# A change to a kernel

A Trainium2 kernel in raw Bass. Each change is traced through the code before it is run; then its result is given, and at the end why.

## The inputs

From the reference program:

~~~python
kernel_name = 'mk_rec_standalone_d1_rec_r8_f9ca40'
~~~

The reference program's inputs, by name, type and shape:

~~~text
r_user_idx: int32 [512]
r_context_idx: int32 [512, 3]
L0_rec_edge_index: int32 [2, 200000]
L0_rec_user_emb: float32 [12500, 32]
L0_rec_service_emb: float32 [6250, 32]
L0_rec_W1: float32 [32, 32]
L0_rec_b1: float32 [32]
L0_rec_W2: float32 [32, 32]
L0_rec_b2: float32 [32]
L0_rec_fc_W: float32 [128, 6250]
L0_rec_fc_b: float32 [6250]
~~~

## The kernel

This version passes the check below. Parts that the changes do not touch are left out, as marked.

~~~python
import concourse.bass as bass
from concourse import mybir
from contextlib import ExitStack
F32 = mybir.dt.float32
F16 = mybir.dt.float16
BF16 = mybir.dt.bfloat16
FP8 = mybir.dt.float8e4
I32 = mybir.dt.int32
I16 = mybir.dt.int16
U8 = mybir.dt.uint8
U16 = mybir.dt.uint16
ALU = mybir.AluOpType
ACT = mybir.ActivationFunctionType
AX = mybir.AxisListType
P = 128
D = 32
D3 = 3 * D
N = 6250
NH = -(-N // P)
# ... lines 20 to 23 left out
EC = E // P
ET = E - EC * P
USED = EC + 1
JH = -(-USED // P)
T = JH * P
BATCH = 512
# ... lines 30 to 32 left out
BANK = 512
PLO = 7
LEVELS = 16
SUBC = 1 << (LEVELS - PLO)
NS = -(-T // SUBC)
NQ2 = NS // 2
GUARD = 1 << 29
# ... lines 40 to 51 stand in the diff
SLOTS = 3
RD = 6
# ... lines 54 to 60 stand in the diff
OH_HALF = 2 * OH_SIDE
TURN_AT = 9
# ... lines 63 to 78 left out
def batch_cols(n):
    return n * BCOL, (n + 1) * BCOL if n < NBATCH - 1 else USED
# ... lines 81 to 93 left out
    return sum(pairs_of(k) for k in range(g))
def gcn_kernel(nc, user_idx, context_idx, edge_index, user_emb, service_emb,
# ... lines 96 to 107 left out
    with ctx:
        def sem(name):
            return ctx.enter_context(nc.semaphore(name))
        def sb(name, shape, dt):
            return ctx.enter_context(nc.sbuf_tensor(name, shape, dt))
        diff = sb("diff", [P, P], F32)
# ... lines 114 to 125 stand in the diff
        sign = sb("sign", [P, PLO], F32)
        half2 = sb("half2", [P, 2], F32)
# ... lines 128 to 131 left out
        high_key = sb("high_key", [P, NH], F32)
        key_step = sb("key_step", [P, NH], F32)
# ... lines 134 to 140 stand in the diff
        W2b = sb("W2b", [P, P], F32)
        bias = sb("bias", [P, 2, D], F32)
        deg = sb("deg", [P, NH], F32)
        dis = sb("dis", [P, NH], F32)
# ... lines 145 to 150 stand in the diff
        window = sb("window", [P, NQ2, NH], I32)
        flags = sb("flags", [P, 4], F32)
# ... lines 153 to 159 stand in the diff
        uidx = sb("uidx", [P, BB], I32)
        cidx = sb("cidx", [P, BB, CTX], I32)
        idx_f = sb("idx_f", [P, BB * (CTX + 1)], F32)
        neg_f = sb("neg_f", [P, BB * (CTX + 1)], F32)
# ... lines 164 to 170 stand in the diff
        ADJ0 = 2 * OH_HALF
        adj_at = [ADJ0 + k * SLOT_BYTES for k in range(SLOTS)] + [0, SLOT_BYTES]
# ... lines 173 to 176 left out
        NT = NH * GC
# ... lines 178 to 181 left out
        code = at(o, NT * 4, I32)
# ... lines 183 to 193 left out
        gath = at(o, RD * 2 * P * 4, F32).rearrange("p (k q t) -> p k q t", k=RD, q=NQ2)
        o += RD * 2 * P * 4
# ... lines 196 to 239 stand in the diff
            return wide(k).rearrange("p (h f) -> p h f", f=D)
        g_lo, g_hi, g_src = wide(0), wide(1), wide(2).bitcast(I32)
# ... lines 242 to 260 left out
        psY = ctx.enter_context(nc.psum_tensor("psY", [P, BANK], F32))
        psX = ctx.enter_context(nc.psum_tensor("psX", [P, BANK], F32))
        ps = [pp[k // 2][:, k % 2 * BANK:(k % 2 + 1) * BANK] for k in range(4)]
        bank = lambda n: pp[n % 6 // 2][:, n % 2 * BANK:(n % 2 + 1) * BANK]
        psT = psX[:, 200:200 + P]
# ... lines 266 to 273 stand in the diff
        clipped, masked, picked, fields, made1, hot_ready = map(sem, ("clipped", "masked", "picked", "fields", "made1", "hot_ready"))
        filled, evicted, y_done, y_set, x_set, x_turned, x_copied, z_done, x_done = map(sem, ("filled", "evicted", "y_done", "y_set", "x_set", "x_turned", "x_copied", "z_done", "x_done"))
        blocks_zero, octal_set, w1_turned, w1_copied, w1_done, w1_set = map(sem, ("blocks_zero", "octal_set", "w1_turned", "w1_copied", "w1_done", "w1_set"))
        spilled = [sem(f"spilled{k}") for k in range(SLOTS)]
        loaded = [sem(f"loaded{k}") for k in range(5)]
        y2_done, y2_read, table_ready = map(sem, ("y2_done", "y2_read", "table_ready"))
        table_out = [sem(f"table_out{k}") for k in range(4)]
        rows_in = [sem(f"rows_in{b}") for b in range(BB)]
        feat_T, feat_copied, fc_mm, fc_read = map(sem, ("feat_T", "feat_copied", "fc_mm", "fc_read"))
        stored = [sem(f"stored{k}") for k in range(4)]
        g_edges, g_set, g_parted, g_x_ready, g_table, g_staged, g_stage_free = map(sem, ("g_edges", "g_set", "g_parted", "g_x_ready", "g_table", "g_staged", "g_stage_free"))
        g_slot_free, g_spread_ready, g_mm, g_summed, g_x_set, g_turned, g_added, g_turn, g_wide = map(sem, ("g_slot_free", "g_spread_ready", "g_mm", "g_summed", "g_x_set", "g_turned", "g_added", "g_turn", "g_wide"))
        g_copied, g_z, g_chain = map(sem, ("g_copied", "g_z", "g_chain"))
        g_rows_in = [sem(f"g_rows_in{k}") for k in range(U)]
        def walk(on_stage, on_turn):
            stages = turns = 0
# ... lines 290 to 299 left out
        sorted_rows = keys[len(PLAN) % 2]
        rows = sorted_rows.rearrange("p (j t) -> p j t", t=P)
# ... lines 302 to 335 stand in the diff
        KEPT = [g % SLOTS for g in ORDER[:3]] + [3, 4]
        place2 = [KEPT[i % 5] for i in range(NG)]
# ... lines 338 to 340 left out
        def write_out(eng, mine):
            out_v = out.rearrange("(p b) n -> p b n", b=BB)
            for n in range(mine, BB * len(OUT_W), 2):
                b, j = divmod(n, len(OUT_W))
                eng.wait_ge(fc_read, b * len(NCH) + sum(1 for c, w in NCH if c < OUT_AT[j] + OUT_W[j]))
# ... lines 346 to 348 left out
        def _(sp):
            sp.dma_start(dst_i[:, 0:EC], edge_index[1, 0:EC * P].rearrange("(p t) -> p t", p=P)).then_inc(edges_in, 16)
# ... lines 351 to 353 left out
            sp.dma_start(X0[:, 0:FULL, :], service_emb[0:FULL * P, :].rearrange("(h l) f -> l h f", l=P)).then_inc(nodes_in, 16)
            sp.dma_start(X0[0:TAIL, FULL, :], service_emb[FULL * P:N, :]).then_inc(nodes_in, 16)
            sp.wait_ge(blocks_zero, 1)
            for k in range(GC):
                sp.dma_start(W1b[k * D:(k + 1) * D, k * D:(k + 1) * D], W1).then_inc(weights_in, 16)
                sp.dma_start(W2b[k * D:(k + 1) * D, k * D:(k + 1) * D], W2).then_inc(weights_in, 16)
# ... lines 360 to 410 left out
        def _(pool):
# ... lines 412 to 415 left out
            iota(chan_i[:], [[0, PLO]], 0, 1)
            iota(dch_i[:], [[1, NH]], 0, 0)
# ... lines 418 to 423 stand in the diff
                nc.gpsimd.indirect_dma_start(feat[:, b, 0:D], None, user_emb,
                    bass.IndirectOffsetOnAxis(ap=ucl[:, b:b + 1], axis=0)).then_inc(users_in, 16)
            pool.wait_ge(part_out, 3)
            pool.wait_ge(windows, 1)
# ... lines 428 to 440 left out
            with pool.If(is_bad == 1):
                pool.wait_ge(x_done, NG)
                iota(g_hi_wide, [[1, NH], [0, D]], 0, 0).then_inc(g_wide, 1)
# ... lines 444 to 459 left out
        def _(act):
            act.dma_start(src_i[:, 0:EC], edge_index[0, 0:EC * P].rearrange("(p t) -> p t", p=P)).then_inc(edges_in, 16)
            for r in range(4):
                w = min(4, NG - 4 * r)
                c = min(4 * GC, NH - 4 * GC * r) * D
                act.wait_ge(w1_turned, r + 1)
                nc.scalar.copy(X_T[:, 0:w * P], pp[2][:, 0:w * P]).then_inc(w1_copied, 1)
# ... lines 467 to 487 stand in the diff
                for q, (c, w) in enumerate(CHUNKS):
                    act.wait_ge(turned, NQ * turns + q + 1)
# ... lines 490 to 494 left out
                    else:
                        for b in range(w // P):
                            s = -1.0 if ((c // P + b) // (half // P)) % 2 else 1.0
# ... lines 498 to 503 stand in the diff
            def set_y(g):
# ... lines 505 to 508 left out
                nc.scalar.copy(y_s[:, g % 2, 0:w], psY[:, 0:w]).then_inc(y_set, 1)
            def copy_x(g):
# ... lines 511 to 514 left out
                nc.scalar.copy(x_T[0:w, :], psT[0:w, :]).then_inc(x_copied, 1)
            for g in range(NG):
# ... lines 517 to 521 left out
                for k in range(pairs_of(g)):
# ... lines 523 to 525 left out
                    nc.scalar.activation(adj8[g % SLOTS][:, n0 * P:n1 * P], pp[gp % 3][:, 0:(n1 - n0) * P],
                                         ACT.Copy, saturate=False).then_inc(evicted, 1)
# ... lines 528 to 543 left out
            with act.Else():
                for layer in range(2):
                    act.wait_ge(g_table, 16 * (layer + 1))
                    with act.Fori(0, TURNS_G) as i:
                        act.wait_ge(g_stage_free, i + (1 + layer * TURNS_G))
                        nc.scalar.copy(g_stage, g_src[:, bass.ds(i * U, U)]).then_inc(g_staged, 1)
# ... lines 550 to 553 left out
        def _(dve):
            n_chain = [0]
            def link(ins):
                n_chain[0] += 1
                ins.then_inc(chain, 1)
                dve.wait_ge(chain, n_chain[0])
            V = nc.vector
            V.memset(src_i[:, EC:T], 0)
# ... lines 562 to 573 stand in the diff
                V.tensor_scalar(bit_i[:, q:q + 1], chan_i[:, q:q + 1], q, 1, ALU.arith_shift_right, ALU.bitwise_and)
# ... lines 575 to 581 stand in the diff
            V.tensor_scalar(row_i[:, 0:1], chan_i[:, 0:1], 63, K_BLK, ALU.bitwise_and, ALU.logical_shift_left)
            V.tensor_scalar(step_i[:], dch_i[:], 23 - K_DCH, None, ALU.arith_shift_right)
            link(V.tensor_scalar(dch_i[:], dch_i[:], K_DCH, None, ALU.logical_shift_left))
            V.tensor_scalar(sign[:], bit_i[:], -2.0, 1.0, ALU.mult, ALU.add)
# ... lines 586 to 593 stand in the diff
                V.tensor_scalar(base2[:, q:q + 1], half2[:, 1:2], float(SUBC * P), float(q * 2 * SUBC * P), ALU.mult, ALU.add)
# ... lines 595 to 613 stand in the diff
            link(V.tensor_scalar(b16, src_i, P - 1, GUARD, ALU.bitwise_and, ALU.bitwise_or))
            V.tensor_tensor(k0, k0, k1, ALU.bitwise_or)
            link(V.tensor_tensor(a16, a16, b16, ALU.bitwise_or))
            link(V.tensor_tensor(key_i, k0, a16, ALU.bitwise_or))
            pad = float_of_bits(PAD_KEY)
            V.memset(key_i[ET:P, EC:EC + 1].bitcast(F32), pad)
# ... lines 620 to 670 stand in the diff
                    V.scalar_tensor_tensor(out=o_low, in0=high, scalar=-1.0, in1=low, op0=ALU.mult, op1=ALU.min)
                    return V.scalar_tensor_tensor(out=o_high, in0=high, scalar=-1.0, in1=low, op0=ALU.mult, op1=ALU.max)
                V.tensor_tensor(o_low, low, high, ALU.min)
                return V.tensor_tensor(o_high, low, high, ALU.max)
            def clamp_indices():
                dve.wait_ge(heads_in, 32)
                for lo, cnt, src, dst, size in ((0, BB, uidx[:], ucl[:], USERS), (BB, BB * CTX, cidx[:].rearrange("p b c -> p (b c)"), ccl[:], N)):
# ... lines 678 to 680 left out
                    link(V.tensor_tensor(f, f, g, ALU.add))
# ... lines 682 to 707 stand in the diff
                    link(V.tensor_tensor(step49[:], dis[:], dis[:], ALU.mult))
# ... lines 709 to 719 stand in the diff
                s, t = keys[cur], keys[1 - cur]
                dve.wait_ge(sorted_to, stages + 1)
                dve.wait_ge(moved, NQ * turns) if turns else None
# ... lines 723 to 731 left out
                if rest:
# ... lines 733 to 737 left out
                    c0, c1 = (o, o + min(rest, h) - w) if mirror or not w else (o + w, o + h)
# ... lines 739 to 741 left out
            def on_turn(step, cur, stages, turns):
# ... lines 743 to 754 stand in the diff
                    dve.wait_ge(part_out, k)
                    V.tensor_tensor(X0, X0, parts[0][:, :, k - 1, :], ALU.subtract).then_inc(rest_ready, 1)
                    dve.wait_ge(rest_ready, k + 1)
                V.tensor_copy(parts[0][:, :, k, :], X0).then_inc(part_out, 1)
# ... lines 759 to 761 left out
            def masks(d, n):
                tile = gath[:, n % RD, :, :].rearrange("p q t -> p (q t)")
                dve.wait_ge(gat[n % RD], 16 * NQ2 * (n // RD + 1))
# ... lines 765 to 768 left out
                V.tensor_scalar(mk16[:, n % MRING, :, :].rearrange("p q t -> p (q t)"), tile, low_key[:, d:d + 1], key_step[:, d:d + 1],
                                ALU.subtract, ALU.mult).then_inc(masked, 1)
# ... lines 771 to 773 left out
            def group_fields(g):
# ... lines 775 to 794 left out
                for th, qu, io, c1, c2, one in sides:
# ... lines 796 to 798 left out
                    for v in range(4):
                        ins = V.scalar_tensor_tensor(out=qu[:, v, :], in0=c2, scalar=float(v), in1=one.bitcast(F32), op0=ALU.is_equal, op1=ALU.mult)
                ins.then_inc(made1, 1)
            def one_hots(g, h):
# ... lines 803 to 808 left out
                for s in range(2):
                    ins = V.tensor_tensor(oh32[h][s][:, 0:(b - a) * 32].rearrange("p (n v w) -> p n v w", w=8, v=4),
# ... lines 811 to 887 left out
            with dve.Else():
# ... lines 889 to 906 left out
                for layer in range(2):
# ... lines 908 to 923 left out
                    for k, (c, w) in enumerate(ZC):
                        ins = V.tensor_tensor(g_y[:, c:c + w, :], ps[k][:, 0:w * D].rearrange("p (h f) -> p h f", f=D), g_x[:, c:c + w, :], ALU.add)
# ... lines 926 to 961 left out
        def _(pe):
            MM = nc.tensor.matmul
# ... lines 964 to 966 left out
            pe.wait_ge(weights_in, 16 * (2 * GC + 2))
            for r in range(4):
# ... lines 969 to 977 left out
                if r:
                    pe.wait_ge(w1_set, r)
                for j in mine:
                    w = min(GC, NH - j * GC) * D
                    ins = MM(pp[2][:, BANK + (j - 4 * r) * P:BANK + (j - 4 * r) * P + w], X_T[0:w, (j - 4 * r) * P:(j - 4 * r + 1) * P],
# ... lines 983 to 1010 stand in the diff
                for q, (c, w) in enumerate(CHUNKS):
                    if turns:
                        pe.wait_ge(moved, NQ * (turns - 1) + q + 1)
                    for b in range(w // P):
# ... lines 1015 to 1029 stand in the diff
                        if q:
                            MM(o, same_block[:], minus_T[:], start=False, stop=False)
                        ins = MM(o, row_sum[:, 2 * q:2 * q + 2, :].rearrange("p s c -> p (s c)"), above[0:NH, 0:NH], start=False, stop=True)
                    ins.then_inc(glue_out, 1)
# ... lines 1034 to 1179 left out
def kernel(**inputs):
# ... lines 1181 to 1186 left out
    for name in _INS:
        a = _np.ascontiguousarray(inputs[name])
        arrays[f"in_{name}_dram"] = a
        args.append(nc.dram_tensor(f"in_{name}_dram", a.shape, _mybir.dt.from_np(a.dtype), kind="ExternalInput").ap())
    args.append(nc.dram_tensor("out_dram", (BATCH, N), _mybir.dt.float32, kind="ExternalOutput").ap())
# ... lines 1192 to 1194 left out
~~~

## The check

Each version is built for the chip and then run in the instruction-level simulator with its race detector on. The run must end, and the outputs must be finite and agree with the reference within bounds. A version can fail by a data race, a semaphore race, a deadlock, NaN or inf, wrong values, a read of memory that it has not written, or a refusal by the build. The simulator fills memory that was never written with NaN and refuses most reads of bytes that still belong to an earlier tile.

## Change 1, to the kernel above

~~~diff
--- before.py
+++ after.py
@@ -40,12 +40,15 @@
 K_DCH, K_BLK, K_DST = 21, 15, 7
 PAD_KEY = GUARD | 63 << K_DCH | 63 << K_BLK
 MULT = 4
-BCOL = 195
+LOW, HIGH, HW, LW = 64, 100, 25, 16
+STEP_LW = 12
+BCOL = 142
 NBATCH = USED // BCOL
+BUFS = 3
 BMAX = USED - (NBATCH - 1) * BCOL
-NDMAX = BMAX // 2
-LORING = 16
-UNITS = 33
+UNITS = LW - STEP_LW + 13
+ROWS = 4 * (LW + 13)
+WORDS = STEP_LW + HW
 GC = 4
 NG = -(-NH // GC)
 PAIR = 8
@@ -54,7 +57,7 @@
 MRING = 8
 PACE = (-14, -8, -2, 4)
 LAG = 3
-TURN_X, COPY_X, LINEAR_X = 13, 14, 17
+TURN_X, COPY_X, LINEAR_X = 19, 20, 23
 ONE8 = 0x42600000
 SLOT_BYTES = NH * GC * P
 OH_SIDE = 100 * P
@@ -114,12 +117,14 @@
         ident = sb("ident", [P, P], F32)
         identb = sb("identb", [P, P], BF16)
         iota_lo = sb("iota_lo", [P, P], F32)
-        iota_half = iota_lo
         above = sb("above", [P, P], F32)
-        steps_back = sb("steps_back", [P, P], F32)
         prefix = sb("prefix", [P, P], F32)
         same_block = sb("same_block", [P, P], F32)
-        tmp_pp = sb("tmp_pp", [P, P], F32)
+        to_low = sb("to_low", [P, 2, P], F32)
+        to_block = sb("to_block", [P, 2, P], F32)
+        rows_w = sb("rows_w", [P, 4], F32)
+        neg_word = sb("neg_word", [P, HW], F32)
+        neg_place = sb("neg_place", [P, 4], F32)
         chan = sb("chan", [P, 1], F32)
         chan_i = sb("chan_i", [P, PLO], I32)
         bit_i = sb("bit_i", [P, PLO], I32)
@@ -134,7 +139,6 @@
         step_i = sb("step_i", [P, NH], I32)
         wide_i = sb("wide_i", [P, NH], I32)
         same_bf = sb("same_bf", [P, NH], BF16)
-        iota8 = sb("iota8", [P, 8, 2 * NH * GC], I16)
         octal = sb("octal", [P, 2 * NH * GC, 8], I16)
         zero_row = sb("zero_row", [1, BANK], BF16)
         W1b = sb("W1b", [P, P], F32)
@@ -145,6 +149,9 @@
         tmp49 = sb("tmp49", [P, NH], F32)
         once = sb("once", [P, NH], F32)
         step49 = sb("step49", [P, NH], F32)
+        sums_s = sb("sums_s", [P, NS * ROWS], F32)
+        column_diff = sb("column_diff", [ROWS, NS, HIGH - 2], F32)
+        next_less = sb("next_less", [P, HIGH - 2], F32)
         count_T = sb("count_T", [P, NQ2, NH], F32)
         minus_T = sb("minus_T", [P, NH], F32)
         row_sum = sb("row_sum", [NH, 2 * NQ2, 64], F32)
@@ -153,7 +160,6 @@
         flag_row = sb("flag_row", [1, P * 4], F32)
         bad = sb("bad", [1, 1], I32)
         worst = sb("worst", [1, 1], F32)
-        parts = [sb(f"parts{k}", [P, NH, 3, D], BF16) for k in range(2)]
         y_s = sb("y_s", [P, 2, GC * D3], F32)
         xs = sb("xs", [P, 2, GC, D], F32)
         x_T = sb("x_T", [P, P], F32)
@@ -164,7 +170,7 @@
         ucl = sb("ucl", [P, BB], I32)
         ccl = sb("ccl", [P, BB * CTX], I32)
         feat = sb("feat", [P, BB, P], F32)
-        ARENA = 158720
+        ARENA = 180224
         arena = sb("arena", [P, ARENA], U8)
         def at(offset, size, dt):
             return arena[:, offset:offset + size].bitcast(dt)
@@ -196,44 +202,38 @@
         mk16 = at(o, MRING * NQ2 * P * 2, U16).rearrange("p (k q t) -> p k q t", k=MRING, q=NQ2)
         mkb = at(o, MRING * NQ2 * P * 2, BF16).rearrange("p (k q t) -> p k q t", k=MRING, q=NQ2)
         o += MRING * NQ2 * P * 2
-        assert o <= ARENA
-        KEYS0 = adj_at[2]
+        PART_B = NH * 3 * D * 2
+        PARTS0 = -(-o // 64) * 64
+        parts = [at(PARTS0 + k * PART_B, PART_B, BF16).rearrange("p (h k f) -> p h k f", k=3, f=D) for k in range(2)]
+        X0_AT = ARENA - NH * D * 4
+        X0 = at(X0_AT, NH * D * 4, F32).rearrange("p (h f) -> p h f", f=D)
+        assert PARTS0 + 2 * PART_B <= X0_AT
         TB = T * 4
+        SAME0 = adj_at[2]
+        same = at(SAME0, JH * (P - MULT) * 4, F32).rearrange("p (j t) -> p j t", t=P - MULT)
+        follow = at(SAME0 + TB, JH * MULT * 4, F32).rearrange("p (j k) -> p j k", k=MULT)
+        same2 = at(SAME0 + TB + JH * MULT * 4, JH * MULT * 4, F32).rearrange("p (j k) -> p j k", k=MULT)
+        X_T = at(SAME0, BANK * 4, F32)
+        KEYS0 = -(-(SAME0 + TB + 2 * JH * MULT * 4) // 64) * 64
         keys = [at(KEYS0 + k * TB, TB, F32) for k in range(2)]
-        same = at(KEYS0 + 2 * TB, JH * (P - MULT) * 4, F32).rearrange("p (j t) -> p j t", t=P - MULT)
-        follow = at(KEYS0 + 3 * TB, JH * MULT * 4, F32).rearrange("p (j k) -> p j k", k=MULT)
-        same2 = at(KEYS0 + 3 * TB + JH * MULT * 4, JH * MULT * 4, F32).rearrange("p (j k) -> p j k", k=MULT)
-        X_T = at(KEYS0 + 2 * TB, BANK * 4, F32)
-        assert 3 * TB + 2 * JH * MULT * 4 <= SLOT_BYTES
+        FREE = KEYS0 + 2 * TB
+        assert FREE <= SAME0 + SLOT_BYTES
         dst_i, src_i, key_i = (at(k * TB, TB, I32) for k in range(3))
-        one_s, one_l, neg_lo = (at(k * TB, TB, F32) for k in (3, 4, 5))
-        one_d = key_i.bitcast(F32)
-        lo_q = at(6 * TB, TB, I32)
-        lo_16 = at(7 * TB, T * 2, I16)
-        o = 7 * TB + T * 2
-        SRC_B = (BMAX + 2) * 64
-        hot_s32 = [at(o + k * SRC_B, SRC_B, I32).rearrange("p (n w) -> p n w", w=16) for k in range(2)]
-        hot_s8 = [at(o + k * SRC_B, SRC_B, FP8) for k in range(2)]
-        o += 2 * SRC_B
-        DST_B = BMAX * 52
-        hot_d32 = [at(o + k * DST_B, DST_B, I32).rearrange("p (n w) -> p n w", w=13) for k in range(2)]
-        hot_d8 = [at(o + k * DST_B, DST_B, FP8).rearrange("p (n c) -> p n c", c=52) for k in range(2)]
-        o += 2 * DST_B
-        lo_thirds = at(o, 8 * NDMAX * 2, BF16).rearrange("p (w n) -> p w n", w=8)
-        o += 8 * NDMAX * 2
-        lo_quads = at(o, 4 * NDMAX * 2, BF16).rearrange("p (n v) -> p n v", v=4)
-        o += 4 * NDMAX * 2
-        step_lo = at(o, LORING * P, FP8).rearrange("p (k c) -> p k c", c=P)
-        o += LORING * P
-        assert o <= KEYS0
-        o = KEYS0 + 3 * TB + 2 * JH * MULT * 4
-        LO_B = NDMAX * P
-        hot_l32 = [at(o + k * LO_B, LO_B, I32).rearrange("p (n w) -> p n w", w=32) for k in range(2)]
-        hot_l8 = [at(o + k * LO_B, LO_B, FP8).rearrange("p (n c) -> p n c", c=P) for k in range(2)]
-        o += 2 * LO_B
-        X0 = at(o, NH * D * 4, F32).rearrange("p (h f) -> p h f", f=D)
-        o += NH * D * 4
-        assert o <= ARENA
+        one_l, lo_q, one_s = dst_i, key_i, at(3 * TB, TB, I32)
+        o = 4 * TB
+        LOW4_B = USED * 4 * 2
+        low4 = at(o, LOW4_B, BF16).rearrange("p (n j) -> p n j", j=4)
+        high4 = at(o + LOW4_B, LOW4_B, BF16).rearrange("p (j n) -> p j n", j=4)
+        o += 2 * LOW4_B
+        ROWS_B, COLS_B = ROWS * BMAX, P * BMAX
+        rows_at, cols_at = [o, FREE, FREE + ROWS_B + COLS_B], [o + ROWS_B, FREE + ROWS_B, o + ROWS_B + COLS_B]
+        assert o + ROWS_B + 2 * COLS_B <= KEYS0 and FREE + 2 * ROWS_B + COLS_B <= X0_AT
+        rows32 = [at(k, ROWS_B, I32).rearrange("p (w n) -> p w n", n=BMAX) for k in rows_at]
+        rows8 = [at(k, ROWS_B, FP8).rearrange("p (w n j) -> p w n j", n=BMAX, j=4) for k in rows_at]
+        cols8 = [at(k, COLS_B, FP8).rearrange("p (c n) -> p c n", n=BMAX) for k in cols_at]
+        cols_pad = [at(k + HIGH * BMAX, (P - HIGH) * BMAX, I32) for k in cols_at]
+        low_i, high_i = (at(cols_at[2] + k * TB, TB, I32) for k in range(2))
+        assert 2 * TB <= HIGH * BMAX
         def wide(k):
             return at(k * GT * 4, GT * 4, F32)
         def wide3(k):
@@ -266,8 +266,8 @@
         psZ = psX[:, 336:336 + P]
         edges_in, nodes_in, weights_in, heads_in, fc_in = map(sem, ("edges_in", "nodes_in", "weights_in", "heads_in", "fc_in"))
         edges_set, consts, chain, sorted_to, turned, moved = map(sem, ("edges_set", "consts", "chain", "sorted_to", "turned", "moved"))
-        codes_set, factors, batch_ready, batch_used, lo_ready, lo_used = map(sem, ("codes_set", "factors", "batch_ready", "batch_used", "lo_ready", "lo_used"))
-        counted, glue_in, glue_out, root_in, root_out, dis_ready, windows = map(sem, ("counted", "glue_in", "glue_out", "root_in", "root_out", "dis_ready", "windows"))
+        codes_set, places_set, pads_zero, words_ready, steps_ready, batch_used = map(sem, ("codes_set", "places_set", "pads_zero", "words_ready", "steps_ready", "batch_used"))
+        counted, sums_set, glue_in, glue_out, root_in, root_out, dis_ready, windows = map(sem, ("counted", "sums_set", "glue_in", "glue_out", "root_in", "root_out", "dis_ready", "windows"))
         rest_ready, part_out, clamped, users_in = map(sem, ("rest_ready", "part_out", "clamped", "users_in"))
         ordered_out, follow_in, flags_set, flags_sum, bad_set = map(sem, ("ordered_out", "follow_in", "flags_set", "flags_sum", "bad_set"))
         gat = [sem(f"gat{k}") for k in range(RD)]
@@ -302,34 +302,26 @@
         TURN_STAGES = []
         walk(skip, lambda step, cur, stages, turns: TURN_STAGES.append(stages))
         LAST_TURN, DONE_TURN = TURNS - 1, TURNS - 2
-        ALL_UNITS = NBATCH * UNITS
-        LAST_UNITS = DONE_TURN - 3
-        weight_of = lambda stages, turns: stages + 8 * turns
-        UNITS_END = weight_of(TURN_STAGES[LAST_UNITS], LAST_UNITS)
+        HIST_END = DONE_TURN - 2
+        def share_of(total, turn_weight, stages, turns):
+            end = TURN_STAGES[HIST_END] + turn_weight * HIST_END
+            return min(total, -(-total * (stages + turn_weight * turns) // end))
         def units_by(stages, turns):
-            return min(ALL_UNITS, UNITS + -(-(ALL_UNITS - UNITS) * weight_of(stages, turns) // UNITS_END))
-        def tiles_by(stages, turns):
-            ready = units_by(stages, turns) // UNITS
-            return min(USED * (stages + turns) // (TURN_STAGES[DONE_TURN] + DONE_TURN), batch_cols(ready - 1)[1])
+            return share_of(NBATCH * UNITS, 5, stages, turns)
+        def words_by(stages, turns):
+            return share_of(NBATCH * WORDS, 2, stages, turns)
+        AHEAD = 7
+        tiles_by = []
         for k in range(DONE_TURN + 1):
-            for stages in range(TURN_STAGES[k - 1] if k else 0, TURN_STAGES[k] + 1):
-                n = -(-units_by(stages, k) // UNITS) - 1
-                assert n < 2 or tiles_by(TURN_STAGES[k], k) >= batch_cols(n - 2)[1], (stages, k, n)
-        def tile_at(t):
-            n = min(t // BCOL, NBATCH - 1)
-            c0, c1 = batch_cols(n)
-            nd = (c1 - c0) // 2
-            i = t - c0
-            if i % 2 == 0 and i // 2 < nd:
-                return n, i // 2, i // 2, None
-            j = i // 2 if i % 2 else nd
-            return n, nd + (i // 2 if i % 2 else i - nd), None, j
-        def scalar_before(t):
-            return sum(1 for k in range(t) if tile_at(k)[3] is not None)
-        STEP_NO = {}
-        for t in range(USED):
-            if tile_at(t)[3] is not None:
-                STEP_NO[t] = len(STEP_NO)
+            early = TURN_STAGES[k] - AHEAD
+            n = sum(t <= early for t in TURN_STAGES[:k])
+            ready = min(units_by(early, n) // UNITS, words_by(early, max(n - 1, 0)) // WORDS)
+            fit = tiles_by[-1] + 15 * (TURN_STAGES[k] - TURN_STAGES[k - 1]) + 20 if k else 14 * AHEAD
+            tiles_by.append(min(fit, batch_cols(ready - 1)[1] if ready else 0))
+        assert tiles_by[-1] == USED
+        for k in range(DONE_TURN + 1):
+            n = max(-(-units_by(TURN_STAGES[k], k + 1) // UNITS), -(-words_by(TURN_STAGES[k], k) // WORDS)) - 1
+            assert n < BUFS or tiles_by[k] >= batch_cols(n - BUFS)[1], (k, n)
         def dis_w(c, w):
             return dis[:, c:c + w].rearrange("p (h o) -> p h o", o=1).to_broadcast((P, w, D))
         ORDER = [10, 11, 12] + list(range(9, -1, -1))
@@ -418,6 +410,9 @@
             iota(chan[:], [[0, 1]], 0, 1).then_inc(consts, 1)
             nc.gpsimd.memset(W1b[:], 0.0)
             nc.gpsimd.memset(W2b[:], 0.0).then_inc(blocks_zero, 1)
+            for pad in cols_pad:
+                ins = nc.gpsimd.memset(pad, 0)
+            ins.then_inc(pads_zero, 1)
             iota(octal[:], [[0, 2 * NH * GC], [1, 8]], 0, 0).then_inc(octal_set, 1)
             pool.wait_ge(clamped, 1)
             for b in range(BB):
@@ -467,21 +462,30 @@
                 act.wait_ge(w1_done, r + 1)
                 nc.scalar.copy(X0[:, 4 * GC * r:4 * GC * r + c // D, :].rearrange("p h f -> p (h f)"), pp[2][:, BANK:BANK + c]).then_inc(w1_set, 1)
             act.wait_ge(codes_set, 1)
-            counted_to = [0]
-            def low_steps(stages, turns):
-                t1 = tiles_by(stages, turns)
-                for t in range(counted_to[0], t1):
-                    n, i, _, j = tile_at(t)
-                    if j is None:
-                        continue
-                    s = STEP_NO[t]
-                    if s >= LORING:
-                        act.wait_ge(lo_used, s - LORING + 1)
-                    c = batch_cols(n)[0] + i
-                    nc.scalar.activation(step_lo[:, s % LORING, :], iota_half[:], ACT.Sign, bias=neg_lo[:, c:c + 1], saturate=False).then_inc(lo_ready, 1)
-                counted_to[0] = t1
+            for j in range(4):
+                nc.scalar.activation(low4[:, :, j], low_i[:, 0:USED], ACT.Identity, bias=neg_place[:, j:j + 1])
+                ins = nc.scalar.activation(high4[:, j, :], high_i[:, 0:USED], ACT.Identity, bias=neg_place[:, j:j + 1])
+            ins.then_inc(places_set, 1)
+            act.wait_ge(places_set, 1)
+            issued = [0]
+            def steps(upto):
+                while issued[0] < upto:
+                    n, u = divmod(issued[0], WORDS)
+                    c0, c1 = batch_cols(n)
+                    if u == 0 and n >= BUFS:
+                        act.wait_ge(batch_used, n - BUFS + 1)
+                    if u < STEP_LW:
+                        w = u
+                        out, src = (t.rearrange("p n j -> p (n j)") for t in (rows8[n % BUFS][:, w, 0:c1 - c0, :], low4[:, c0:c1, :]))
+                    else:
+                        w = u - STEP_LW
+                        out, src = cols8[n % BUFS][:, 4 * w:4 * w + 4, 0:c1 - c0], high4[:, :, c0:c1]
+                    ins = nc.scalar.activation(out, src, ACT.Sign, bias=neg_word[:, w:w + 1], saturate=False)
+                    if u == WORDS - 1:
+                        ins.then_inc(steps_ready, 1)
+                    issued[0] += 1
             def on_turn(step, cur, stages, turns):
-                low_steps(stages, turns)
+                steps(words_by(stages, turns))
                 dst = keys[1 - cur]
                 _, level, left = step
                 half = 1 << max(level + 1 - PLO - 1, 0)
@@ -498,6 +502,8 @@
                             ins = nc.scalar.mul(dst[:, c + b * P:c + (b + 1) * P], ps[q][:, b * P:(b + 1) * P], s)
                     ins.then_inc(moved, 1)
                 if turns == DONE_TURN:
+                    act.wait_ge(counted, 1)
+                    nc.scalar.copy(sums_s[:], psY[:, 0:NS * ROWS]).then_inc(sums_set, 1)
                     act.wait_ge(root_in, 1)
                     nc.scalar.activation(dis[:], tmp49[:], ACT.Sqrt).then_inc(root_out, 1)
             walk(skip, on_turn)
@@ -562,12 +568,6 @@
             V.memset(X0[:, FULL, :], 0.0)
             V.memset(dst_i[:, EC:T], -P).then_inc(edges_set, 1)
             V.memset(zero_row[:], 0.0)
-            V.memset(flags[:], 0.0)
-            V.memset(follow, 0.0)
-            for k in range(2):
-                V.memset(hot_s32[k][:, :, 13:16], 0)
-                V.memset(hot_s32[k][:, 0, 0:13], 0)
-                V.memset(hot_s32[k][:, BCOL + 1:BMAX + 2, 0:13], 0)
             dve.wait_ge(consts, 1)
             link(V.tensor_scalar(diff[:], iota_lo[:], chan[:], None, ALU.subtract))
             for q in range(PLO):
@@ -575,7 +575,8 @@
             V.tensor_scalar(ident[:], diff[:], 0.0, None, ALU.is_equal)
             V.tensor_scalar(identb[:], diff[:], 0.0, None, ALU.is_equal)
             V.tensor_scalar(above[:], diff[:], 0.0, None, ALU.is_gt)
-            V.tensor_scalar(steps_back[:], diff[:], 1.0, None, ALU.is_equal)
+            V.tensor_scalar(neg_word[:], iota_lo[:, 0:HW], -4.0, 0.5, ALU.mult, ALU.add)
+            V.tensor_scalar(neg_place[:], iota_lo[:, 0:4], -1.0, None, ALU.mult)
             V.tensor_scalar(same_block[:], diff[:], 64.0, None, ALU.is_equal)
             V.tensor_scalar(half2[:, 1:2], chan[:], 64.0, None, ALU.is_ge)
             V.tensor_scalar(half2[:, 0:1], chan[:], 64.0, None, ALU.is_lt)
@@ -586,8 +587,6 @@
             V.tensor_scalar(dch_i[:], dch_i[:], GUARD, None, ALU.bitwise_or)
             V.tensor_scalar(wide_i[:], step_i[:], 1.0, 54.0, ALU.mult, ALU.add)
             V.tensor_scalar(step_i[:], step_i[:], -1.0, 213.0, ALU.mult, ALU.add)
-            V.tensor_tensor(steps_back[:], ident[:], steps_back[:], ALU.subtract)
-            V.tensor_scalar(tmp_pp[:], diff[:], 1.0 - P, None, ALU.is_equal)
             V.tensor_copy(prefix[:, 0:64], above[:, 0:64])
             V.tensor_scalar(prefix[:, 64:P], above[:, 64:P], half2[:, 1:2], None, ALU.mult)
             for q in range(NQ2):
@@ -595,19 +594,16 @@
             link(V.memset(tmp49[:], 0.0))
             V.tensor_scalar(tmp49[:].bitcast(I32), wide_i[:], 23, None, ALU.logical_shift_left)
             V.tensor_tensor(low_key[:].bitcast(I32), dch_i[:], row_i[:, 0:1].to_broadcast((P, NH)), ALU.bitwise_or)
-            V.tensor_tensor(steps_back[:], steps_back[:], tmp_pp[:], ALU.add)
             V.tensor_tensor(prefix[:], prefix[:], same_block[:], ALU.subtract)
             V.tensor_scalar(key_step[:].bitcast(I32), step_i[:], 23, None, ALU.logical_shift_left)
             link(V.tensor_tensor(same_block[:], same_block[:], ident[:], ALU.add))
             V.scalar_tensor_tensor(out=same_block[:], in0=diff[:], scalar=-64.0, in1=same_block[:], op0=ALU.is_equal, op1=ALU.add)
-            for w in range(7):
-                V.memset(iota8[:, w, :], w)
-            link(V.memset(iota8[:, 7, :], 7))
+            link(V.memset(flags[:], 0.0))
             V.scalar_tensor_tensor(out=high_key[:], in0=tmp49[:], scalar=3.0, in1=low_key[:], op0=ALU.mult, op1=ALU.add)
             link(V.tensor_tensor(low_key[:], low_key[:], tmp49[:], ALU.subtract))
             dve.wait_ge(edges_in, 64)
             k0, k1 = keys[0].bitcast(I32), keys[1].bitcast(I32)
-            a16, b16 = one_s.bitcast(I32), one_l.bitcast(I32)
+            a16, b16 = one_s, low_i
             V.tensor_scalar(k0, dst_i, K_DCH - 7, 63 << K_DCH, ALU.logical_shift_left, ALU.bitwise_and)
             V.tensor_scalar(k1, dst_i, P - 1, K_DST, ALU.bitwise_and, ALU.logical_shift_left)
             V.tensor_scalar(a16, src_i, K_BLK - 7, 63 << K_BLK, ALU.logical_shift_left, ALU.bitwise_and)
@@ -620,51 +616,30 @@
             link(V.memset(key_i[:, EC + 1:T].bitcast(F32), pad))
             V.tensor_scalar(keys[0], key_i.bitcast(F32), sign[:, 0:1], None, ALU.mult).then_inc(sorted_to, 1)
             dve.wait_ge(sorted_to, 1)
-            V.tensor_scalar(lo_q, dst_i, 2, 3, ALU.arith_shift_right, ALU.bitwise_and)
-            V.tensor_scalar(one_d.bitcast(I32), dst_i, 26 - 7, 3 << 26, ALU.logical_shift_left, ALU.bitwise_and)
-            V.tensor_scalar(one_s.bitcast(I32), src_i, 26 - 7, 3 << 26, ALU.logical_shift_left, ALU.bitwise_and)
-            V.tensor_scalar(one_l.bitcast(I32), dst_i, 26, 3 << 26, ALU.logical_shift_left, ALU.bitwise_and)
-            link(V.tensor_scalar(neg_lo.bitcast(I32), dst_i, 4, 7, ALU.arith_shift_right, ALU.bitwise_and))
-            link(V.tensor_copy(lo_16, neg_lo.bitcast(I32)))
-            for tile in (one_d, one_s, one_l):
-                V.tensor_scalar(tile.bitcast(I32), tile.bitcast(I32), ONE8, None, ALU.bitwise_or)
+            V.tensor_scalar(low_i, dst_i, LOW - 1, None, ALU.bitwise_and)
+            V.tensor_scalar(high_i, dst_i, 6, None, ALU.arith_shift_right).then_inc(codes_set, 1)
+            V.tensor_scalar(one_s, src_i, 26 - 7, 3 << 26, ALU.logical_shift_left, ALU.bitwise_and)
+            link(V.tensor_scalar(lo_q, dst_i, 2, LW - 1, ALU.arith_shift_right, ALU.bitwise_and))
             V.tensor_scalar(src_i, src_i, 9, None, ALU.arith_shift_right)
-            link(V.tensor_scalar(neg_lo.bitcast(I32), dst_i, P - 1, None, ALU.bitwise_and))
-            V.tensor_scalar(neg_lo, neg_lo.bitcast(I32), -1.0, 0.5, ALU.mult, ALU.add).then_inc(codes_set, 1)
-            link(V.tensor_scalar(dst_i, dst_i, 9, None, ALU.arith_shift_right))
+            link(V.tensor_scalar(one_l, dst_i, 26, 3 << 26, ALU.logical_shift_left, ALU.bitwise_and))
+            for tile in (one_s, one_l):
+                ins = V.tensor_scalar(tile, tile, ONE8, None, ALU.bitwise_or)
+            link(ins)
             issued = [0]
             def histogram(upto):
                 while issued[0] < upto:
                     n, u = divmod(issued[0], UNITS)
                     c0, c1 = batch_cols(n)
-                    nb = c1 - c0
-                    nd = nb // 2
-                    if u == 0 and n >= 2:
-                        dve.wait_ge(batch_used, n - 1)
-                    if u < 13:
-                        V.scalar_tensor_tensor(out=hot_d32[n % 2][:, 0:nb, u], in0=dst_i[:, c0:c1], scalar=float(u),
-                                               in1=one_d[:, c0:c1], op0=ALU.is_equal, op1=ALU.mult)
-                    elif u < 26:
-                        V.scalar_tensor_tensor(out=hot_s32[n % 2][:, 1:1 + nb, u - 13], in0=src_i[:, c0:c1], scalar=float(u - 13),
-                                               in1=one_s[:, c0:c1], op0=ALU.is_equal, op1=ALU.mult)
-                    elif u == 26:
-                        if n:
-                            dve.wait_ge(batch_ready, n)
-                        V.tensor_tensor(lo_thirds[:, :, 0:nd], iota8[:, :, 0:nd],
-                                        lo_16[:, c0:c0 + nd].rearrange("p (o n) -> p o n", o=1).to_broadcast((P, 8, nd)), ALU.is_equal)
-                    elif u < 31:
-                        ins = V.scalar_tensor_tensor(out=lo_quads[:, 0:nd, u - 27], in0=lo_q[:, c0:c0 + nd], scalar=float(u - 27),
-                                                     in1=one_l[:, c0:c0 + nd], op0=ALU.is_equal, op1=ALU.mult)
-                        if u == 30:
-                            ins.then_inc(factors, 1)
-                    else:
-                        dve.wait_ge(factors, n + 1)
-                        a, b = (0, nd // 2) if u == 31 else (nd // 2, nd)
-                        ins = V.tensor_tensor(hot_l32[n % 2][:, a:b, :].rearrange("p n (w v) -> p n w v", v=4),
-                                              lo_thirds[:, :, a:b].rearrange("p w (n o) -> p n w o", o=1).to_broadcast((P, b - a, 8, 4)),
-                                              lo_quads[:, a:b, :].rearrange("p n (o v) -> p n o v", o=1).to_broadcast((P, b - a, 8, 4)), ALU.mult)
-                        if u == 32:
-                            ins.then_inc(batch_ready, 1)
+                    if u == 0 and n >= BUFS:
+                        dve.wait_ge(batch_used, n - BUFS + 1)
+                    if u == 0 and n == BUFS - 1:
+                        dve.wait_ge(w1_set, 4)
+                    w = STEP_LW + u
+                    code, one, value = (lo_q, one_l, w) if w < LW else (src_i, one_s, w - LW)
+                    ins = V.scalar_tensor_tensor(out=rows32[n % BUFS][:, w, 0:c1 - c0], in0=code[:, c0:c1], scalar=float(value),
+                                                 in1=one.bitcast(F32)[:, c0:c1], op0=ALU.is_equal, op1=ALU.mult)
+                    if u == UNITS - 1:
+                        ins.then_inc(words_ready, 1)
                     issued[0] += 1
             def exchange(o_low, o_high, low, high, turned_sign):
                 if turned_sign:
@@ -682,26 +657,43 @@
                     link(V.tensor_scalar(f, f, 0.0, float(size - 1), ALU.max, ALU.min))
                     link(V.tensor_copy(dst, f))
                 dve.sem_inc(clamped, 1)
+            def glue_matrices():
+                for k, (bound, weight) in enumerate(((LOW, 0.5), (4 * STEP_LW, 0.25))):
+                    V.tensor_scalar(rows_w[:, k:k + 1], chan[:], float(bound), weight, ALU.is_lt, ALU.mult)
+                V.tensor_scalar(rows_w[:, 2:3], chan[:], 0.0, 0.25, ALU.is_equal, ALU.mult)
+                V.memset(to_low[:, 0, LOW:P], 0.0)
+                V.memset(to_low[:, 1, 0:LOW], 0.0)
+                V.tensor_scalar(next_less[:], diff[:, 0:HIGH - 2], -1.0, None, ALU.is_equal)
+                link(V.tensor_scalar(to_block[:, 0, :], diff[:], -64.0, 0.5, ALU.is_equal, ALU.mult))
+                V.tensor_tensor(next_less[:], ident[:, 0:HIGH - 2], next_less[:], ALU.subtract)
+                V.tensor_tensor(rows_w[:, 3:4], rows_w[:, 0:1], rows_w[:, 1:2], ALU.subtract)
+                V.tensor_scalar(to_low[:, 1, LOW:P], diff[:, 0:LOW], -1.0, rows_w[:, 1:2], ALU.is_equal, ALU.mult)
+                link(V.tensor_scalar(to_block[:, 1, :], ident[:], half2[:, 1:2], 0.5, ALU.mult, ALU.mult))
+                link(V.tensor_scalar(to_low[:, 0, 0:LOW], ident[:, 0:LOW], rows_w[:, 3:4], None, ALU.mult))
+                link(V.tensor_tensor(to_low[:, 0, 0:LOW], to_low[:, 0, 0:LOW], to_low[:, 1, LOW:P], ALU.subtract))
+                last = to_low[:, 0, 4 * STEP_LW - 1:4 * STEP_LW]
+                V.tensor_tensor(rows_w[:, 2:3], rows_w[:, 2:3], rows_w[:, 0:1], ALU.subtract)
+                link(V.tensor_tensor(last, last, rows_w[:, 1:2], ALU.add))
+                link(V.tensor_tensor(last, last, rows_w[:, 1:2], ALU.add))
+                link(V.tensor_tensor(last, last, rows_w[:, 2:3], ALU.add))
+                link(V.tensor_copy(to_low[:, 1, LOW:P], to_low[:, 0, 0:LOW]))
             def glue(part):
                 if part == 0:
-                    dve.wait_ge(counted, 1)
-                    V.tensor_scalar(once[:], psY[:, 0:NH], 2.0, None, ALU.mult)
-                    V.tensor_copy(step49[:], psY[:, 64:64 + NH])
-                    for s2 in range(2):
-                        r = slice(64 * s2, 64 * s2 + 64)
-                        c_of = psY[r, 128:128 + 64 * NS].rearrange("p (q s c) -> p q s c", s=2, c=64)[:, :, s2, 0:NH]
-                        V.tensor_copy(count_T[r, :, :], c_of)
-                        ins = V.tensor_scalar(minus_T[r, :], c_of[:, 0, :], -1.0, None, ALU.mult)
-                    ins.then_inc(glue_in, 1)
+                    dve.wait_ge(glue_out, 1)
+                    V.tensor_copy(column_diff[:].rearrange("p s b -> p (s b)"), psX[0:ROWS, 0:NS * (HIGH - 2)]).then_inc(glue_in, 1)
                 elif part == 1:
-                    dve.wait_ge(glue_out, 1)
-                    link(V.tensor_scalar(deg[:], psX[:, 0:NH], 0.5, 1.0, ALU.mult, ALU.add))
+                    dve.wait_ge(glue_out, 2)
+                    link(V.tensor_scalar(deg[:], psX[:, 0:NH], 1.0, None, ALU.add))
                     V.reciprocal(tmp49[:], deg[:]).then_inc(root_in, 1)
+                    V.tensor_copy(count_T[:], psX[:, 64:64 + 64 * NQ2].rearrange("p (q c) -> p q c", c=64)[:, :, 0:NH])
+                    V.tensor_scalar(minus_T[:], psX[:, 64:64 + NH], -1.0, None, ALU.mult).then_inc(glue_in, 1)
+                elif part == 2:
+                    dve.wait_ge(glue_out, 3)
                     link(V.tensor_scalar(once[:], psX[:, 192:192 + NH], float(P), None, ALU.is_gt))
                     V.tensor_reduce(flags[:, 0:1], once[:], axis=AX.X, op=ALU.max)
                     V.tensor_copy(row_sum[:], psX[0:NH, 50:50 + 2 * NQ2].rearrange("p (s o) -> p s o", o=1).to_broadcast((NH, 2 * NQ2, 64))).then_inc(glue_in, 1)
-                elif part == 2:
-                    dve.wait_ge(glue_out, 2)
+                elif part == 3:
+                    dve.wait_ge(glue_out, 4)
                     V.tensor_tensor(window[:], psX[:, 64:64 + 64 * NQ2].rearrange("p (q c) -> p q c", c=64)[:, :, 0:NH],
                                     base2[:].rearrange("p (q o) -> p q o", o=1).to_broadcast((P, NQ2, NH)), ALU.add).then_inc(windows, 1)
                     dve.wait_ge(root_out, 1)
@@ -709,11 +701,12 @@
                     link(V.tensor_tensor(step49[:], step49[:], deg[:], ALU.mult))
                     link(V.tensor_scalar(step49[:], step49[:], -0.5, 1.5, ALU.mult, ALU.add))
                     V.tensor_tensor(dis[:], dis[:], step49[:], ALU.mult).then_inc(dis_ready, 1)
-            GLUE_AT = {TURN_STAGES[DONE_TURN] + 1: 0, TURN_STAGES[DONE_TURN] + 4: 1, TURN_STAGES[DONE_TURN] + 7: 2}
+            GLUE_AT = {TURN_STAGES[DONE_TURN] + d: part for part, d in enumerate((2, 4, 6, 8))}
             def on_stage(step, cur, stages, turns):
                 histogram(units_by(stages, turns))
                 if stages == 60:
                     clamp_indices()
+                    glue_matrices()
                 if stages in GLUE_AT:
                     glue(GLUE_AT[stages])
                 _, level, bit, mirror, domain = step
@@ -743,12 +736,13 @@
                 histogram(units_by(stages, turns + 1))
                 if turns == LAST_TURN:
                     V.tensor_copy(same_bf[:], same_block[:, 0:NH])
+                    dve.wait_ge(batch_used, NBATCH)
+                    V.memset(follow, 0.0)
                     dve.wait_ge(w1_set, 4)
                     dve.wait_ge(dis_ready, 1)
                     V.tensor_tensor(X0, X0, dis_w(0, NH), ALU.mult).then_inc(rest_ready, 1)
                     dve.wait_ge(rest_ready, 1)
                     V.tensor_copy(parts[0][:, :, 0, :], X0).then_inc(part_out, 1)
-            histogram(UNITS)
             walk(on_stage, on_turn)
             def split(k):
                 if k:
@@ -983,28 +977,25 @@
                              W1b[0:w, 0:w], start=True, stop=True)
                 ins.then_inc(w1_done, 1)
             counted_to = [0]
-            def count_tiles(stages, turns):
-                t1 = tiles_by(stages, turns)
-                for t in range(counted_to[0], t1):
-                    n, i, on_v, on_s = tile_at(t)
+            def count_tiles(upto):
+                for t in range(counted_to[0], upto):
+                    n = min(t // BCOL, NBATCH - 1)
                     c0, c1 = batch_cols(n)
-                    if t == c0:
-                        pe.wait_ge(batch_ready, n + 1)
-                    s = (c0 + i) // SUBC
-                    chunk = hot_d8[n % 2][:, i, 0:NH]
-                    block_at = (i + 1) * 64 - (64 if s % 2 else 0)
-                    if on_v is not None:
-                        MM(psY[:, 0:NH], hot_l8[n % 2][:, on_v, :], chunk, start=False, stop=False)
-                    else:
-                        pe.wait_ge(lo_ready, STEP_NO[t] + 1)
-                        MM(psY[:, 64:64 + NH], step_lo[:, STEP_NO[t] % LORING, :], chunk, start=False, stop=False).then_inc(lo_used, 1)
-                    ins = MM(psY[:, 128 + 64 * s:128 + 64 * s + NH], hot_s8[n % 2][:, block_at:block_at + P], chunk, start=False, stop=False)
+                    i = t - c0
+                    if i == 0:
+                        if n == 0:
+                            pe.wait_ge(pads_zero, 1)
+                        pe.wait_ge(words_ready, n + 1)
+                        pe.wait_ge(steps_ready, n + 1)
+                    s = t // SUBC
+                    ins = MM(psY[:, ROWS * s:ROWS * (s + 1)], cols8[n % BUFS][:, :, i], rows8[n % BUFS][:, :, i, :], start=False, stop=False)
                     if t == c1 - 1:
                         ins.then_inc(batch_used, 1)
-                counted_to[0] = t1
+                counted_to[0] = max(counted_to[0], upto)
             def on_turn(step, cur, stages, turns):
                 src = keys[cur]
-                count_tiles(stages, turns)
+                if turns <= DONE_TURN:
+                    count_tiles(tiles_by[turns])
                 if turns == DONE_TURN:
                     MM(psY[:, :], zero_row[0:1, 0:P], zero_row[0:1, :], start=False, stop=True).then_inc(counted, 1)
                 pe.wait_ge(sorted_to, stages + 1)
@@ -1015,15 +1006,28 @@
                         ins = nc.tensor.transpose(ps[q][:, b * P:(b + 1) * P], src[:, c + b * P:c + (b + 1) * P], ident[:])
                     ins.then_inc(turned, 1)
                 if turns == DONE_TURN:
+                    pe.wait_ge(sums_set, 1)
+                    for s in range(NS):
+                        ins = MM(psX[0:ROWS, (HIGH - 2) * s:(HIGH - 2) * (s + 1)], sums_s[:, ROWS * s:ROWS * (s + 1)], next_less[:], start=True, stop=True)
+                    ins.then_inc(glue_out, 1)
                     pe.wait_ge(glue_in, 1)
-                    MM(psX[:, 0:NH], steps_back[:], step49[:], start=True, stop=False)
-                    MM(psX[:, 0:NH], ident[:], once[:], start=False, stop=True)
+                    halves = column_diff[:].rearrange("p s (c k) -> p s k c", k=2)
+                    for s in range(NS):
+                        for k in range(2):
+                            MM(psX[:, 0:NH], to_low[0:ROWS, k, :], halves[:, s, k, :], start=(s == 0 and k == 0), stop=(s == NS - 1 and k == 1))
+                    for q in range(NQ2):
+                        for h in range(2):
+                            for k in range(2):
+                                ins = MM(psX[:, 64 + 64 * q:64 + 64 * q + NH], to_block[0:ROWS, h, :], halves[:, 2 * q + h, k, :],
+                                         start=(h == 0 and k == 0), stop=(h == 1 and k == 1))
+                    ins.then_inc(glue_out, 1)
+                    pe.wait_ge(glue_in, 2)
                     for q in range(NQ2):
                         MM(psX[0:NH, 50 + 2 * q:52 + 2 * q], count_T[:, q, :], half2[:], start=True, stop=True)
                     for q in range(NQ2):
                         ins = MM(psX[:, 192:192 + NH], same_block[:], count_T[:, q, :], start=(q == 0), stop=(q == NQ2 - 1))
                     ins.then_inc(glue_out, 1)
-                    pe.wait_ge(glue_in, 2)
+                    pe.wait_ge(glue_in, 3)
                     for q in range(NQ2):
                         o = psX[:, 64 + 64 * q:64 + 64 * q + NH]
                         MM(o, prefix[:], count_T[:, q, :], start=True, stop=False)
~~~

### Trace

1. Hunks in order.
- Constants: BCOL 195 to 142; adds LOW, HIGH, HW, LW, STEP_LW, BUFS=3, ROWS, WORDS; drops NDMAX and LORING. TURN_X, COPY_X, LINEAR_X move.
- SBUF: drops `steps_back`, `tmp_pp`, `iota8` and separate `parts`; adds `to_low`, `to_block`, `rows_w`, `neg_word`, `neg_place`, `sums_s`, `column_diff`, `next_less`. ARENA grows to 180224.
- Arena: `parts`, `X0`, `same`, `X_T`, `keys` move; three-deep `rows8`/`cols8`, `cols_pad`, `low4`/`high4`, `low_i`/`high_i` appear.
- Semaphores: `places_set`, `pads_zero`, `words_ready`, `steps_ready`, `sums_set` replace `factors`, `batch_ready`, `lo_ready` and `lo_used`.
- Schedule: `share_of`, `words_by`, list `tiles_by`.
- Pool: three pad memsets, then `pads_zero`.
- ACT: `low4`, `high4`, `steps`, copy of psY to `sums_s`.
- DVE: codes, `histogram`, `glue_matrices`, four-part `glue`, later memset of `follow`.
- PE: one matmul per tile into psY; new glue matmuls in psX.

2. Sizes. NH = ceil(6250/128) = 49, SLOT_BYTES = 49*4*128 = 25088, OH_HALF = 25600, ADJ0 = 51200, so SAME0 = `adj_at[2]` = 51200 + 50176 = 101376. The line that sets E is left out. The old layout bounds it: for E = 200000, USED = 1563, BMAX = 198, and its lower region ends at 100536 against KEYS0 = 101376. The new BCOL 142 times 11 is exactly EC = 1562. E = 200000 is therefore taken: T = 1664, TB = 6656, NS = 4, NBATCH = 11, BMAX = 1563 - 1420 = 143.

3. Do the new regions fit? KEYS0 = roundup(101376 + 6656 + 416) = 108480, FREE = 121792, at most 126464. LOW4_B = 12504, o = 26624 + 25008 = 51632. ROWS_B = 116*143 = 16588, COLS_B = 18304. `rows_at` = 51632, 121792, 156684; `cols_at` = 68220, 138380, 86524. Lower end: 51632 + 16588 + 36608 = 104828, at most 108480. Upper end: 173272, at most X0_AT = 173952. All starts divide by 4. The asserts hold. SBUF outside the arena loses about 45 KB (`parts` 37632, `iota8` 6272, two [P,P] tensors) and gains roughly 6 KB, against 21504 of arena growth, so the total falls.

4. The assert compares the lower end with KEYS0, not with SAME0. Between 101376 and 104828 `cols8[2]` shares bytes with `same` and with `X_T = at(SAME0, BANK * 4, F32)`, which covers 101376..103424. `cols_pad[2]` starts at 86524 + 100*143 = 100824 and runs 4004 bytes to 104828. It contains all of `X_T`. Is anything ordering their writers?

5. Writers of those bytes. Pool: `for pad in cols_pad: ins = nc.gpsimd.memset(pad, 0)`, then `pads_zero`. It comes after the memset that increments `blocks_zero`. ACT: `act.wait_ge(w1_turned, r + 1)` then `nc.scalar.copy(X_T[:, 0:w * P], ...)`. PE reads `X_T` in the W1 matmuls.
The chain from Pool to ACT is `blocks_zero` to SP, `weights_in` to PE, `w1_turned` to ACT. It starts at the memset of `W2b`, in front of the pad memsets, so it does not cover them. `pads_zero` is waited on only by PE in `count_tiles`, at n == 0, after the whole W1 section. PE lines 964 to 966 and 969 to 977 are left out, but they are unchanged and cannot name the new semaphore. The Trainium skill's overview states that engines are independent and that unsynchronised access to one memory is a hazard. Pool's write of `cols_pad[2]` and ACT's write of `X_T` are unordered, as are PE's reads of `X_T`.

6. Does `if u == 0 and n == BUFS - 1: dve.wait_ge(w1_set, 4)` close this? It holds DVE before it writes `rows32[2]` at 156684..173272, which does not touch `X_T`. It does nothing for Pool. ACT's own writes to `cols8[2]` columns 0..99 stop at 100824, so they leave the pad alone.

7. Consequence if Pool wins. The pad is zeroed, then `X_T` floats cover pad bytes 101376..103424, columns about 103 to 118 of `cols8[2]`. No line zeroes them again. Batch 2 feeds `cols8[2][:, :, i]` as 128 stationary columns, so float bytes read as FP8 reach psY partitions 103..118. `next_less` is 0 there, yet a NaN times 0 stays NaN in the glue matmul. If Pool runs late instead, but still inside the W1 section, `X_T` is zeroed under PE. Neither of these two orders is right, but the unordered pair comes earlier.

8. Codes. `low_i`, `high_i` at 86524..99836 are read by ACT before ACT's own batch 2 writes, with `places_set` waited between. `one_l` overwrites `dst_i` after the `link` on `lo_q`; `lo_q` overwrites `key_i` after `sorted_to` 1. `low_i` as `b16` is linked before its rewrite. These are ordered.

9. Ring reuse: for n = 3 both DVE and ACT wait `batch_used` >= 1, the increment on batch 0's last tile. For n = 10 the value is 8, batch 7, the same slot (10 % 3 = 7 % 3 = 1). PE waits `words_ready` and `steps_ready` n + 1. The slot counts agree.

10. PSUM: psY takes 4*116 = 464 columns, psX 4*98 = 392, each within 512. PE's sum matmuls wait `sums_set`; the next psX writes wait `glue_in` 1 behind the DVE copy of `column_diff`; later parts wait 2 and 3. Each accumulation group is closed before the next opens. At DONE_TURN ACT issues `moved` before waiting on `counted`, and PE issues `counted` before `turned`, so no cycle shows.

11. LAST_TURN: DVE waits `batch_used` 11 before writing `follow` (108032) and `parts[0]`. That closes the reuse of the counting buffers.

12. Weighing. The layout fits and the new counting handshake is sound. The fault met first is the early overlap of `cols_pad[2]` (Pool) with `X_T` (ACT write, PE read), with no semaphore between. It needs no particular timing to be unordered. NaN would follow later, from batch 2. The forecast is a data race reported at the W1 stage; the second candidate is NaN, should the detector not see the pair.

Verdict before the run: it fails with a data race (chance of passing: 7 in 100).

### Result

The version failed with a data race.

~~~text
RaceCondition: Single-core race (core 0)
WRITE(arena) without proper synchronization with prior op WRITE(arena) which is Pool instruction #14, but this WRITE is only synchronized with Pool instructions through #11.
Prior Instruction I-204 :  PL Memset out=[dt.int32@arena_set+25206:[[45056, 128], [1, 1001]]] mode=Const constant=0  update:S[pads_zero]++1
Current Instruction I-796 : ACT TensorCopy wait:S[w1_turned]>=1 out=[dt.float32@arena_set+25344:[[45056, 128], [1, 512]]] in=[dt.float32@pp2_set:[[1024, 128], [1, 512]]]  update:S[w1_copied]++1
~~~

## Trying a fix

Step 5 found it. Prior I-204, Pool #14, zeroes 1001 words of `cols_pad[2]`; ACT I-796 writes 512 words of `X_T` there, synchronised only through Pool #11. The last pad memset needs a wait for `w1_set` at 4, which follows every `X_T` use.

~~~diff
--- before.py
+++ after.py
@@ -411,8 +411,9 @@
             nc.gpsimd.memset(W1b[:], 0.0)
             nc.gpsimd.memset(W2b[:], 0.0).then_inc(blocks_zero, 1)
+            iota(octal[:], [[0, 2 * NH * GC], [1, 8]], 0, 0).then_inc(octal_set, 1)
+            pool.wait_ge(w1_set, 4)
             for pad in cols_pad:
                 ins = nc.gpsimd.memset(pad, 0)
             ins.then_inc(pads_zero, 1)
-            iota(octal[:], [[0, 2 * NH * GC], [1, 8]], 0, 0).then_inc(octal_set, 1)
             pool.wait_ge(clamped, 1)
             for b in range(BB):
~~~

`w1_set` at 4 follows all ACT writes and PE reads of `X_T`, so the pads are zeroed afterwards and stay zero until counting. The W1 section needs only `blocks_zero` from the printed Pool code, already issued, and PE asks for `pads_zero` after W1; `octal` moves ahead, so its consumer cannot close a cycle. The space total is unchanged. The remaining risk is a hidden fault in the new glue arithmetic or in left-out arena views. Chance of passing: 84 in 100.

The patched version passed the check.

The pass confirms the ordering in the simulator; the patched version was not run on a chip. It cures the fault and keeps the layout. It gives up some overlap: the first two pads, which miss `X_T`, wait too. "needs a wait for `w1_set`" is too strong, as `w1_done` at 4 also follows the reads. "needs only `blocks_zero`" omits `consts`, which W1's left-out transposes likely need through `ident`.

## Why change 1 failed

The rule, from the message and the Trainium skill's overview: two accesses on two engines to the same bytes, at least one of them a write, need a semaphore path between them, in either direction, and it must cover the very instructions that overlap. A chain that starts at an earlier Pool instruction says nothing of a memset issued behind it.

Before the change Pool had no `cols_pad` memsets; the printed padding of the counting buffers, on `hot_s32`, ran on DVE and lay elsewhere than `X_T`.

On a chip. The Trainium skill's overview calls unsynchronised access to one memory a real hazard. A late memset, still inside the W1 section, would zero `X_T` under PE; an early one leaves `X_T` bytes in the pad. Neither outcome was run.

The trace in hindsight. The forecast was right, with the reported pair. Steps 4 and 5 decided it, and step 6 correctly found that the `w1_set` wait does not hold Pool.

Step 3 is false at "`parts` 37632": two buffers of 49\*3\*32\*2 = 9408 give 18816. The removals are then 18816 + 6272 + 1024 = 26112, not "about 45 KB". Additions are 5996 plus 21504, so "the total falls" is false: it grows by 1388 bytes before any padding.

Step 3's "The asserts hold" also covers `PARTS0 + 2 * PART_B <= X0_AT`, whose `o` rests on left-out lines. Step 2 inferred E = 200000; the printed addresses agree with the resulting layout. The pass of the patched version settles the fit and the handshake of steps 9 and 10 for the simulator.

To carry over. When scratch regions are packed anew and an early memset is added on another engine, compute the memset's byte range against each early user. Then check that either the user waits on an increment that covers that memset, not one issued before it, or, as in the patch, the memset waits on an increment that follows the user's last access.
